# A change to a kernel

A Trainium2 kernel in Tile for eight cores. Each change is traced through the code before it is run; then its result is given, and at the end why.

## The inputs

From the reference program:

~~~python
kernel_name = 'mk_macaron_d1_jaxref_r4_38c966'
~~~

The reference program's inputs, by name, type and shape, before any split over the cores:

~~~text
L0_attn_x: bfloat16 [4, 512, 512]
L0_attn_w_in: bfloat16 [2560, 512]
L0_attn_w_out: bfloat16 [512, 512]
L0_ffn_switch_w: bfloat16 [8, 262144]
L0_ffn_switch_b: bfloat16 [8]
L0_ffn_w1: bfloat16 [8, 32, 32]
L0_ffn_b1: bfloat16 [8, 32]
L0_ffn_w2: bfloat16 [8, 32, 32]
L0_ffn_b2: bfloat16 [8, 32]
L0_ffn_w3: bfloat16 [512, 512]
L0_ffn_b3: bfloat16 [512]
~~~

## The kernel

This version passes the check below.

~~~python
import ml_dtypes
import numpy as np
import concourse.bass as bass
from concourse import mybir
from concourse.libnrt import (
    TRN2_NUM_CORES_PER_NODE as NODE,
    PhysicalAddress,
    get_dma_mask_from_physical,
    logical_to_physical_core_id,
)
BF = mybir.dt.bfloat16
F32 = mybir.dt.float32
U32 = mybir.dt.uint32
I32 = mybir.dt.int32
OP = mybir.AluOpType
AF = mybir.ActivationFunctionType
AX = mybir.AxisListType
GROUPS = [list(range(8))]
LN_EPS = 1e-5
RMS_EPS = 1.1920928955078125e-07
def input_shard_spec():
    return {}
def _constants():
    p = np.arange(128)
    ident = np.eye(128)
    same = (p[:, None] % 32 == p[None, :] % 32)
    spread = np.stack([same & (p[:, None] // 32 == c) for c in range(4)], 1).astype(np.float32)
    diag = (p[:, None] % 32 == np.arange(32)[None, :]).astype(np.float32)
    heads = np.zeros((128, 4, 16))
    for j in range(4):
        heads[p, j, 4 * j + p // 32] = 1.0
    cb = np.concatenate(
        [ident, 2 * ident, diag, heads.reshape(128, 64), spread.reshape(128, 512)], 1
    ).astype(ml_dtypes.bfloat16)
    headsT = heads.transpose(2, 1, 0).reshape(16, 512).astype(ml_dtypes.bfloat16)
    batch = (p[:, None] // 32 == np.arange(4)[None, :]).astype(np.float32)
    odd = np.broadcast_to(np.array([[0.0, 1.0]]), (128, 2))
    cf = np.concatenate([ident, batch, odd], 1).astype(np.float32)
    return cb, headsT, cf
def kernel(tc, ins, outs):
    ET = mybir.EngineType
    with tc.manual_schedule(engines={ET.PE, ET.DVE, ET.Activation, ET.SP, ET.Pool}):
        _body(tc, ins, outs)
def _body(tc, ins, outs):
    ET = mybir.EngineType
    nc = tc.nc
    x = ins["L0_attn_x"]
    w_in, w_out = ins["L0_attn_w_in"], ins["L0_attn_w_out"]
    sw, sb = ins["L0_ffn_switch_w"], ins["L0_ffn_switch_b"]
    w1, b1 = ins["L0_ffn_w1"], ins["L0_ffn_b1"]
    w2, b2 = ins["L0_ffn_w2"], ins["L0_ffn_b2"]
    w3, b3 = ins["L0_ffn_w3"], ins["L0_ffn_b3"]
    out = outs[0]
    cb_np, headsT_np, cf_np = _constants()
    cb_d = nc.inline_tensor(cb_np, name="c_bf")
    headsT_d = nc.inline_tensor(headsT_np, name="c_headsT")
    cf_d = nc.inline_tensor(cf_np, name="c_f32")
    with tc.sbuf_pool(name="c", bufs=1) as cp, tc.sbuf_pool(name="w", bufs=2) as wp, tc.psum_pool(
        name="ps", bufs=4
    ) as pp, tc.psum_pool(name="acc", bufs=3) as ap_, tc.psum_pool(name="dm", bufs=1) as dp:
        def ps(dt=F32, shape=(128, 512)):
            return pp.tile(list(shape), dt, name="ps", tag="ps")
        def acc():
            return ap_.tile([128, 512], F32, name="acc", tag="acc")
        zb = cp.tile([128, 512], BF, name="zb")
        nc.vector.memset(zb[:], 0.0)
        dum = dp.tile([128, 512], F32, name="dum")
        def keep_warm(n):
            for _ in range(n):
                nc.tensor.matmul(dum[:], zb[:, 0:128], zb[:], start=True, stop=True)
        mhalf = cp.tile([128, 8], F32, name="mhalf")
        nc.gpsimd.memset(mhalf[:], -0.5)
        econst = cp.tile([128, 8], F32, name="econst")
        nc.gpsimd.memset(econst[:], float(np.e))
        warm = cp.tile([128, 1], F32, name="warm")
        nc.gpsimd.tensor_tensor(warm[:], econst[:, 0:1], mhalf[:, 0:1], OP.pow)
        sw3 = sw[:, :].rearrange("e (s d) -> s e d", d=512)
        xs = [cp.tile([128, 2, 256], BF, name="xs%d" % g) for g in range(2)]
        ws = cp.tile([128, 8, 256], BF, name="ws")
        cf = cp.tile([128, 134], F32, name="cf")
        xr = cp.tile([128, 2, 512], BF, name="xr")
        W = cp.tile([128, 2, 8, 512], BF, name="W")
        def after(i, what):
            tc.add_manual_dep(
                i.ins, what.ins.name, mybir.DependencyInfo(mybir.DependencyClass.Sync, mybir.DependencyReason.DATA),
                reason="loads start behind an exchange")
        x_rows = x[:, :, :].rearrange("b s d -> (b s) d")
        for arm in tc.SwitchCoreId([ET.SP, ET.Activation], n=NODE):
            r = arm.logical % 8
            for g, eng in enumerate((nc.sync, nc.scalar)):
                eng.dma_start(
                    out=xs[g][:],
                    in_=x[2 * g : 2 * g + 2, r * 64 : r * 64 + 64, :].rearrange("b s (h d) -> (s h) b d", h=2))
            nc.sync.dma_start(out=cf[:], in_=cf_d[:, :])
            for h, eng in enumerate((nc.sync, nc.scalar)):
                eng.dma_start(
                    out=ws[:, 4 * h : 4 * h + 4],
                    in_=sw3[r * 64 : r * 64 + 64, 4 * h : 4 * h + 4, :].rearrange("s e (h d) -> (s h) e d", h=2))
            nc.sync.dma_start(out=xr[:], in_=x_rows[r * 256 : r * 256 + 256, :].rearrange("(t p) d -> p t d", p=128))
        nc.scalar.preload_act_table(AF.Sqrt)
        half_sp = nc.sync.partition_id() % 2
        pid = nc.vector.partition_id()
        slot = (pid // 2) * 2
        half = pid % 2
        wn = cp.tile([128, 2, 2, 32], BF, name="wn")
        nc.gpsimd.dma_start(out=wn[:, 0], in_=w1[:, :, :].rearrange("(c e) f d -> (e f) c d", c=2))
        nc.gpsimd.dma_start(out=wn[:, 1], in_=w2[:, :, :].rearrange("(c e) f d -> (e f) c d", c=2))
        rows = cp.tile([1, 2568], BF, name="rows")
        for w, b in enumerate((b1, b2)):
            nc.gpsimd.dma_start(
                out=rows[:, w * 1024 : w * 1024 + 1024].rearrange("o (e h f) -> o e h f", e=8, h=4),
                in_=b[None, :, None, :].broadcast_to([1, 8, 4, 32]))
        C = cp.tile([128, 864], BF, name="C")
        nc.gpsimd.dma_start(out=C[:], in_=cb_d[:, :])
        nc.gpsimd.dma_start(out=rows[:, 2048:2560], in_=b3[None, :])
        nc.gpsimd.dma_start(out=rows[:, 2560:2568], in_=sb[None, :])
        headsT = cp.tile([16, 4, 128], BF, name="headsT")
        nc.gpsimd.dma_start(out=headsT[:].rearrange("p a b -> p (a b)"), in_=headsT_d[:, :])
        b3row, sbrow = rows[:, 2048:2560], rows[:, 2560:2568]
        ident, ident2, DG = C[:, 0:128], C[:, 128:256], C[:, 256:288]
        HEADS = C[:, 288:352].rearrange("p (j h) -> p j h", j=4)
        SPREAD = C[:, 352:864].rearrange("p (e m) -> p e m", e=4)
        identf = cf[:, 0:128]
        W1all = cp.tile([128, 8, 4, 32], BF, name="W1all")
        nc.vector.memset(W1all[:], 0.0)
        W2all = cp.tile([128, 8, 32], BF, name="W2all")
        ball = cp.tile([128, 2, 8], F32, name="ball")
        epst = cp.tile([128, 1], F32, name="epst")
        nc.vector.memset(epst[:], LN_EPS)
        ones1 = cp.tile([1, 128], BF, name="ones1")
        nc.vector.memset(ones1[:], 1.0)
        onesf = cp.tile([128, 128], F32, name="onesf")
        nc.vector.memset(onesf[:], 1.0)
        near = [(i, i + 1) for i in range(1, 8)]
        every = [[cp.tile([128, hi - lo, 512], BF, name="every%d_%d" % (t, lo)) for lo, hi in near] for t in range(2)]
        def diag_logits(pst, nm):
            msk = wp.tile([128, 8, 32], F32, name="msk" + nm)
            nc.vector.tensor_tensor(
                msk[:], pst.rearrange("p (e m) -> p e m", e=8), DG[:, None, :].broadcast_to([128, 8, 32]), OP.mult)
            part = wp.tile([128, 8], F32, name="part" + nm)
            nc.vector.reduce_sum(part[:], msk[:], AX.X)
            return part
        class Exchange:
            def __init__(self, dst):
                self.dst = dst
                self.cm = tc.collective(replica_groups=GROUPS, shared_outs=[dst], sems=1)
                self.cc = self.cm.__enter__()
            def send(self, src):
                (recv,) = self.cc.sems
                inc = self.cc.remote_dma_broadcast_einops(self.dst, src, remote_sem=recv, repeat="R p f -> S p R f")
                self.cc.wait_inc(recv, inc, acquire=[self.dst])
                self.cm.__exit__(None, None, None)
        def transpose_token_tile(src, dst, t, ev):
            pt = ps(BF, (128, 4, 128))
            for j in range(4):
                nc.tensor.transpose(pt[:, j, :], src[:, j * 128 : (j + 1) * 128], ident)
            ev(dst[:, t], pt[:])
        def layernorms(srcs, dst, keep, scale, st, nm, fill, then):
            mv = wp.tile([128, 2, 2], F32, name="mv" + nm)
            rs = wp.tile([128, 2], F32, name="rs" + nm)
            nb = wp.tile([128, 1], F32, name="nb" + nm)
            def tail(t):
                nc.vector.bn_aggr(mv[:, t, :], st[:, t, :])
                nc.gpsimd.tensor_tensor(rs[:, t : t + 1], mv[:, t, 1:2], mhalf[:, 0:1], OP.pow)
            nc.vector.bn_stats(st[:, 0, 0:6], srcs[0])
            nc.scalar.activation(keep[:, 0], srcs[0], AF.Copy, scale=scale)
            tail(0)
            nc.vector.bn_stats(st[:, 1, 0:6], srcs[1])
            nc.vector.scalar_tensor_tensor(nb[:], mv[:, 0, 0:1], -1.0, rs[:, 0:1], OP.mult, OP.mult)
            nc.scalar.activation(dst[:, 0], srcs[0], AF.Identity, bias=nb[:], scale=rs[:, 0:1])
            tail(1)
            fill()
            then(0)
            nc.vector.tensor_scalar(dst[:, 1], srcs[1], mv[:, 1, 0:1], rs[:, 1:2], OP.subtract, OP.mult)
            then(1)
            nc.scalar.activation(keep[:, 1], srcs[1], AF.Copy, scale=scale)
        RW = cp.tile([128, 2, 64], BF, name="RW")
        exs = [cp.tile([128, 8], F32, name="ex%d" % i) for i in range(2)]
        never = "max_index over 8 values"
        def ffn(L, xT, fin_acc, nm, ex, early):
            top = wp.tile([128, 8], F32, name="top" + nm)
            idx = wp.tile([128, 8], U32, name="idx" + nm)
            nc.vector.max(top[:], L[:])
            nc.vector.max_index(idx[:], top[:], L[:])
            dl = wp.tile([128, 7], F32, name="dl" + nm)
            nc.vector.tensor_scalar(dl[:], top[:, 1:8], top[:, 0:1], None, OP.subtract)
            nc.gpsimd.tensor_tensor(ex[:, 1:8], econst[:, 1:8], dl[:], OP.pow)
            early()
            def expert(k, engines):
                return nc.values_load(
                    idx[0:1, k : k + 1], engines=engines, min_val=0, max_val=7, skip_runtime_bounds_check_because=never)
            H = wp.tile([128, 2, 2, 512], BF, name="H" + nm)
            z = wp.tile([128, 2, 512], BF, name="z" + nm)
            W2 = wp.tile([128, 2, 32], BF, name="W2" + nm)
            ei, ev = [], [expert(k, [ET.DVE]) for k in range(2)]
            for t in range(2):
                for k in range(2):
                    hp = ps()
                    if t == 0:
                        ei.append(expert(k, [ET.PE, ET.Activation]))
                    nc.tensor.matmul(
                        hp[:], W1all[:, bass.ds(ei[k], 1)].rearrange("p o h f -> p (o h f)"),
                        xT[:, t].rearrange("p j m -> p (j m)"), start=True, stop=True)
                    nc.scalar.activation(H[:, t, k], hp[:], AF.Gelu, bias=ball[:, 0, bass.ds(ei[k], 1)])
            w2 = [W2all[:, bass.ds(e, 1), :].rearrange("p o d -> p (o d)") for e in ev]
            nc.vector.tensor_copy(W2[:, 0], w2[0])
            nc.vector.tensor_scalar(W2[:, 1], w2[1], ex[:, 1:2], None, OP.mult)
            sm = wp.tile([128, 1], F32, name="sm" + nm)
            nc.vector.reduce_sum(sm[:], ex[:], AX.X)
            b2s = wp.tile([128, 1], F32, name="b2s" + nm)
            nc.vector.scalar_tensor_tensor(
                b2s[:], ball[:, 1, bass.ds(ev[1], 1)], ex[:, 1:2], ball[:, 1, bass.ds(ev[0], 1)], OP.mult, OP.add)
            rsm = wp.tile([128, 1], F32, name="rsm" + nm)
            nc.vector.reciprocal(rsm[:], sm[:])
            b2g = wp.tile([128, 1], F32, name="b2g" + nm)
            nc.vector.tensor_tensor(b2g[:], b2s[:], rsm[:], OP.mult)
            xb = wp.tile([128, 2, 512], BF, name="xb" + nm)
            for t in range(2):
                nc.vector.tensor_scalar(xb[:, t], xT[:, t].rearrange("p j m -> p (j m)"), b2g[:], None, OP.add)
            for t in range(2):
                o = ps()
                for k in range(2):
                    for h in range(4):
                        g = slice(32 * h, 32 * h + 32)
                        nc.tensor.matmul(
                            o[g, :], W2[g, k], H[g, t, k], start=(k == 0), stop=(k == 1), tile_position=(32 * h, 32 * h))
                for q in range(2):
                    m = slice(256 * q, 256 * q + 256)
                    nc.vector.scalar_tensor_tensor(
                        z[:, t, m], o[:, m], rsm[:], xb[:, t, m], OP.mult, OP.add)
            for t in range(2):
                for j in range(4):
                    nc.tensor.matmul(fin_acc[t][:], z[:, t, j * 128 : (j + 1) * 128], w3T[:, j, :], start=False, stop=(j == 3))
        ev1 = cp.tile([128, 8, 8], F32, name="ev1")
        ex1 = Exchange(ev1[:])
        keep_warm(15)
        st2 = cp.tile([128, 4, 2, 6], F32, name="st2")
        for b in range(4):
            nc.vector.bn_stats(st2[:, b, 0, :], xs[b // 2][:, b % 2, :])
        nc.vector.stream_shuffle(st2[:, :, 1, :], st2[:, :, 0, :], [p ^ 1 for p in range(32)])
        mvs = cp.tile([128, 4, 2], F32, name="mvs")
        for b in range(4):
            nc.vector.bn_aggr(mvs[:, b, :], st2[:, b].rearrange("p h s -> p (h s)"))
        sds = cp.tile([128, 4], F32, name="sds")
        nc.scalar.activation(sds[:], mvs[:, :, 1], AF.Sqrt, bias=epst[:])
        BSEL = cp.tile([128, 128], F32, name="BSEL")
        nc.vector.tensor_scalar(BSEL[:], onesf[:], cf[:, bass.ds(128 + pid // 2, 1)], None, OP.mult)
        nc.vector.transpose(out=RW[:, 0, 0:32], in_=wn[:, 0, 0, :])
        rss = cp.tile([128, 4], F32, name="rss")
        nc.vector.reciprocal(rss[:], sds[:])
        nbs = cp.tile([128, 1], F32, name="nbs")
        nbs_i = nc.vector.scalar_tensor_tensor(nbs[:], mvs[:, 3, 0:1], -1.0, rss[:, 3:4], OP.mult, OP.mult)
        after(nc.sync.dma_start(out=W[:, 0, 0:4], in_=sw3[bass.ds(half_sp * 256, 128), 0:4, :]), nbs_i)
        xsn = cp.tile([128, 4, 256], BF, name="xsn")
        nc.scalar.activation(xsn[:, 3, :], xs[1][:, 1, :], AF.Identity, bias=nbs[:], scale=rss[:, 3:4])
        for b in range(3):
            nc.vector.tensor_scalar(xsn[:, b, :], xs[b // 2][:, b % 2, :], mvs[:, b, 0:1], rss[:, b : b + 1], OP.subtract, OP.mult)
        nc.vector.transpose(out=RW[:, 0, 32:64], in_=wn[:, 1, 0, :])
        nc.vector.transpose(out=RW[:, 1, 0:32], in_=wn[:, 0, 1, :])
        nc.vector.transpose(out=RW[:, 1, 32:64], in_=wn[:, 1, 1, :])
        lps = ps()
        for dc in range(8):
            for b in range(4):
                nc.tensor.matmul(
                    lps[32 * b : 32 * b + 32, 0:256], xsn[:, b, dc * 32 : dc * 32 + 32], ws[:, :, dc * 32 : dc * 32 + 32],
                    start=(dc == 0), stop=(dc == 7), tile_position=(0, 32 * b))
        wps = ps(F32, (128, 8, 64))
        for e in range(8):
            nc.tensor.matmul(wps[:, e], SPREAD[:, e % 4], RW[:, e // 4, :], start=True, stop=True)
        for h in range(4):
            nc.scalar.copy(W1all[32 * h : 32 * h + 32, :, h, :], wps[32 * h : 32 * h + 32, :, 0:32])
        nc.scalar.copy(W2all[:], wps[:, :, 32:64])
        a1 = [acc(), acc()]
        for t in range(2):
            nc.tensor.matmul(a1[t][:], ident2, xr[:, t], start=True, stop=False)
            nc.tensor.matmul(a1[t][:], ones1[:], b3row, start=False, stop=False)
        bps = ps()
        for e in range(16):
            nc.tensor.matmul(bps[:, e : e + 1], rows[:, e * 128 : e * 128 + 128], ones1[:, 0:1], start=True, stop=True)
        keep_warm(2)
        sto = cp.tile([128, 2, 6], F32, name="sto")
        mvo = cp.tile([128, 2, 2], F32, name="mvo")
        nc.vector.bn_stats(sto[:, 0, :], xr[:, 0, :])
        part1 = diag_logits(lps[:, 0:256], "1")
        ex1.send(part1[:])
        sbpad = cp.tile([1, 8, 8], BF, name="sbpad")
        nc.gpsimd.memset(sbpad[:], 0.0)
        for r in range(0, 8, 2):
            nc.gpsimd.tensor_copy(sbpad[:, r, :], sbrow)
        dz = cp.tile([128, 4, 256], F32, name="dz")
        nc.gpsimd.memset(dz[:], 0.0)
        Tt = cp.tile([128, 4, 4], F32, name="Tt")
        nc.gpsimd.memset(Tt[:], 1e-6)
        tt = cp.tile([128, 4, 3], F32, name="tt")
        two = cp.tile([128, 1], F32, name="two")
        nc.gpsimd.memset(two[:], 2.0)
        for e in exs:
            nc.gpsimd.memset(e[:, 0:1], 1.0)
        lst = [cp.tile([128, 2, 12], F32, name="lst%d" % i) for i in range(2)]
        for i, e in enumerate((4 * LN_EPS, LN_EPS)):
            nc.gpsimd.memset(lst[i][:], 0.0)
            nc.gpsimd.memset(lst[i][:, :, 8:9], 512 * e)
        nc.vector.bn_stats(sto[:, 1, :], xr[:, 1, :])
        for t in range(2):
            nc.vector.bn_aggr(mvo[:, t, :], sto[:, t, :])
        nc.vector.tensor_copy(ball[:], bps[:, 0:16].rearrange("p (w e) -> p w e", w=2))
        sdo = cp.tile([128, 2], F32, name="sdo")
        nc.scalar.activation(sdo[:], mvo[:, :, 1], AF.Sqrt, bias=epst[:])
        rso = cp.tile([128, 2], F32, name="rso")
        nc.vector.reciprocal(rso[:], sdo[:])
        xn = cp.tile([128, 2, 512], BF, name="xn")
        xT = cp.tile([128, 2, 4, 128], BF, name="xTa")
        nc.scalar.preload_act_table_set("gelu_and_others")
        def normalise(t):
            nc.vector.tensor_scalar(xn[:, t], xr[:, t], mvo[:, t, 0:1], rso[:, t : t + 1], OP.subtract, OP.mult)
        normalise(0)
        normalise(1)
        l1 = ps()
        nc.tensor.matmul(l1[:, 64:72], ones1[:], sbrow, start=True, stop=True)
        nc.tensor.matmul(l1[:, 0:64], BSEL[:], ev1[:].rearrange("p r e -> p (r e)"), start=True, stop=True)
        xT_ev = []
        for t in range(2):
            transpose_token_tile(xn[:, t], xT, t, lambda o, i: xT_ev.append((o, i)))
        nc.scalar.copy(*xT_ev[0])
        keep_warm(2)
        L1 = wp.tile([128, 8], F32, name="L1")
        e1_done = nc.vector.reduce_sum(L1[:], l1[:, 0:72].rearrange("p (r e) -> p e r", e=8), AX.X)
        w3T = cp.tile([128, 4, 512], BF, name="w3T")
        after(nc.sync.dma_start_transpose(out=w3T[:], in_=w3[:, :]), e1_done)
        winT = cp.tile([128, 5, 4, 512], BF, name="winT")
        for n in (3, 1, 2, 0, 4):
            after(nc.sync.dma_start_transpose(out=winT[:, n], in_=w_in[n * 512 : (n + 1) * 512, :]), e1_done)
        woT = cp.tile([128, 4, 512], BF, name="woT")
        after(nc.sync.dma_start_transpose(out=woT[:], in_=w_out[:, :]), e1_done)
        nc.sync.dma_start(out=W[:, 0, 4:8], in_=sw3[bass.ds(half_sp * 256, 128), 4:8, :])
        nc.sync.dma_start(out=W[:, 1], in_=sw3[bass.ds(half_sp * 256 + 128, 128), :, :])
        x1T_ev = []
        ffn(L1, xT, a1, "1", exs[0], lambda: nc.vector.tensor_copy(*xT_ev[1]))
        nc.scalar.preload_act_table_set("sigmoid_and_others")
        xn2 = cp.tile([128, 2, 512], BF, name="xn2")
        x2T = cp.tile([128, 2, 4, 128], BF, name="x2T")
        x1 = cp.tile([128, 2, 512], F32, name="x1")
        a2 = [acc(), None]
        def inject2():
            keep_warm(3)
            nc.tensor.matmul(a2[0][:], identf, x1[:, 0], start=True, stop=False)
        layernorms(
            [a1[0][:], a1[1][:]], xn2, x1, 0.5, lst[0], "b", inject2,
            lambda t: transpose_token_tile(xn2[:, t], x2T, t, nc.vector.tensor_copy if t else nc.scalar.copy))
        def pair(n, h):
            b = ps(F32, (128, 2, 256))
            for jj in range(2):
                j = 2 * h + jj
                for d in range(4):
                    nc.tensor.matmul(
                        b[:, jj], winT[:, n, d, j * 128 : (j + 1) * 128], x2T[:, :, d, :], start=(d == 0), stop=(d == 3))
            return b
        def big(dt, nm):
            return cp.tile([128, 4, 256], dt, name=nm)
        aa = big(F32, "aa")
        kk, vv, kv = big(BF, "kk"), big(BF, "vv"), big(BF, "kv")
        qq, sq, gt, ng = big(BF, "qq"), big(BF, "sq"), big(BF, "gt"), big(BF, "ng")
        Pc, Pf, uu, hh = big(BF, "Pc"), big(BF, "Pf"), big(BF, "uu"), big(BF, "hh")
        gq, vg, yy = big(BF, "gq"), big(BF, "vg"), big(BF, "yy")
        S = [slice(0, 2), slice(2, 4)]
        fl = "p j m -> p (j m)"
        ch = "p j (c s) -> p (j c) s"
        evc = cp.tile([128, 8, 4], F32, name="evc")
        ms = cp.tile([128, 32], F32, name="ms")
        yb = cp.tile([128, 32], F32, name="yb")
        ybu = cp.tile([128, 32], I32, name="ybu")
        t2 = cp.tile([128, 32], F32, name="t2")
        rib = cp.tile([128, 2, 16], BF, name="rib")
        ssp = ps()
        def rsqrt_pieces():
            yield nc.vector.tensor_scalar(ms[:], ssp[:, 0:32], 1.0 / 32, RMS_EPS, OP.mult, OP.add)
            yield nc.vector.tensor_scalar(ybu[:], ms[:].bitcast(I32), 1, None, OP.logical_shift_right)
            yield nc.vector.tensor_scalar(yb[:].bitcast(I32), ybu[:], -1.0, float(0x5F3759DF), OP.mult, OP.add)
            for it in range(2):
                yield nc.vector.tensor_tensor(t2[:], yb[:], yb[:], OP.mult)
                yield nc.vector.scalar_tensor_tensor(t2[:], t2[:], -0.5, ms[:], OP.mult, OP.mult)
                dst = yb[:] if it < 1 else rib[:].rearrange("p t h -> p (t h)")
                yield nc.vector.scalar_tensor_tensor(dst, t2[:], 1.5, yb[:], OP.add, OP.mult)
        rsq = rsqrt_pieces()
        def p_a(h):
            pa = pair(3, h)
            nc.scalar.activation(aa[:, S[h]], pa[:], AF.Sigmoid, bias=two[:])
        def prefix(h):
            nc.vector.tensor_scalar(aa[:, S[h]], aa[:, S[h]], 0.6, 0.9995, OP.max, OP.min)
            nc.vector.tensor_scalar(
                dz[:, S[h]].rearrange(ch, c=4)[:, :, 0], aa[:, S[h]].rearrange(ch, c=4)[:, :, 0], 1e6, None, OP.mult)
            nc.vector.tensor_tensor_scan(
                Pc[:, S[h]].rearrange(fl), aa[:, S[h]].rearrange(fl), dz[:, S[h]].rearrange(fl), 0.0, OP.mult, OP.max)
        def full_prefix(h):
            tot = Pc[:, S[h]].rearrange("p j (c s) -> p j c s", c=4)[:, :, 0:3, 63]
            nc.gpsimd.tensor_scalar(tt[:, S[h]], tot, 1e-6, None, OP.mult)
            for c in range(3):
                nc.gpsimd.tensor_tensor(Tt[:, S[h], c + 1], Tt[:, S[h], c], tt[:, S[h], c], OP.mult)
            nc.gpsimd.tensor_tensor(
                Pf[:, S[h]].rearrange("p j (c s) -> p j c s", c=4), Pc[:, S[h]].rearrange("p j (c s) -> p j c s", c=4),
                Tt[:, S[h], :, None].broadcast_to([128, 2, 4, 64]), OP.mult)
        def head_sums():
            for t in range(2):
                for j in range(4):
                    nc.tensor.matmul(
                        ssp[:, t * 16 : t * 16 + 16], sq[:, j, t * 128 : (t + 1) * 128], HEADS[:, j, :],
                        start=(j == 0), stop=(j == 3))
        def p_kv(h):
            pk = pair(1, h)
            nc.scalar.activation(kk[:, S[h]], pk[:], AF.Tanh)
            pv = pair(2, h)
            nc.scalar.copy(vv[:, S[h]], pv[:])
        def p_q(h):
            pq = pair(0, h)
            nc.scalar.activation(sq[:, S[h]], pq[:], AF.Square)
            nc.scalar.copy(qq[:, S[h]], pq[:])
        def kv_product(h):
            nc.vector.tensor_tensor(kv[:, S[h]], kk[:, S[h]], vv[:, S[h]], OP.mult)
        def update(j):
            nc.vector.scalar_tensor_tensor(uu[:, j], Pc[:, j], 1.0, kv[:, j], OP.min, OP.mult)
        def scan(j):
            nc.vector.tensor_tensor_scan(hh[:, j], aa[:, j], uu[:, j], 0.0, OP.mult, OP.add)
        p_a(0)
        p_a(1)
        prefix(0)
        p_kv(0)
        prefix(1)
        kv_product(0)
        p_q(0)
        full_prefix(0)
        full_prefix(1)
        nc.gpsimd.tensor_copy(evc[:, 0, 0:1], winT[:, 4, 0, 0:1])
        nc.gpsimd.tensor_copy(evc[:, 0, 0:1], woT[:, 0, 0:1])
        ex2 = Exchange(evc[:])
        for j in range(2):
            update(j)
            scan(j)
        p_q(1)
        pk = pair(1, 1)
        nc.scalar.activation(kk[:, S[1]], pk[:], AF.Tanh)
        head_sums()
        pv = pair(2, 1)
        nc.scalar.copy(vv[:, S[1]], pv[:])
        for _ in range(7):
            next(rsq)
        kv_product(1)
        next(rsq)
        update(2)
        next(rsq)
        scan(2)
        update(3)
        scan(3)
        hl = cp.tile([128, 4], F32, name="hl")
        nc.vector.tensor_copy(hl[:], hh[:, :, 255])
        def p_g(h):
            pg = pair(4, h)
            nc.scalar.activation(gt[:, S[h]], pg[:], AF.Sigmoid)
            nc.scalar.activation(ng[:, S[h]], pg[:], AF.Sigmoid, scale=-1.0)
        p_g(0)
        nc.gpsimd.tensor_tensor(qq[:, S[0]], qq[:, S[0]], gt[:, S[0]], OP.mult)
        p_g(1)
        ex2.send(hl[:])
        rT = ps(BF, (128, 2, 128))
        for t in range(2):
            nc.tensor.transpose(rT[0:16, t, :], rib[:, t, :], ident)
        a2[1] = acc()
        nc.tensor.matmul(a2[1][:], identf, x1[:, 1], start=True, stop=False)
        riT = cp.tile([16, 256], BF, name="riT")
        nc.scalar.copy(riT[:], rT[0:16].rearrange("p t m -> p (t m)"))
        rpb = cp.tile([128, 2, 4, 128], BF, name="rpb")
        for t in range(2):
            rp = ps(F32, (128, 4, 128))
            for j in range(4):
                nc.tensor.matmul(rp[:, j], headsT[:, j, :], riT[:, 128 * t : 128 * t + 128], start=True, stop=True)
            nc.scalar.copy(rpb[:, t], rp[:])
        nc.scalar.preload_act_table_set("gelu_and_others")
        def wo(src, t, js, stop=False):
            for j in js:
                nc.tensor.matmul(
                    a2[t][:], src[:, j, t * 128 : (t + 1) * 128], woT[:, j, :], start=False, stop=(stop and j == 3))
        def v_gate(h):
            nc.vector.tensor_tensor(vg[:, S[h]], vv[:, S[h]], ng[:, S[h]], OP.mult)
            for t in range(2):
                wo(vg, t, (2 * h, 2 * h + 1))
        T = [slice(0, 128), slice(128, 256)]
        car = cp.tile([128, 4], F32, name="car")
        def q_gate(t):
            nc.vector.tensor_tensor(gq[:, :, T[t]], qq[:, :, T[t]], rpb[:, t], OP.mult)
        def carry_in():
            nc.vector.tensor_scalar(
                car[:], evc[:, bass.ds(slot, 1), :].rearrange("p o f -> p (o f)"), cf[:, bass.ds(132 + half, 1)], None, OP.mult)
            nc.gpsimd.tensor_tensor(Pf[:, :, T[1]], Pf[:, :, T[1]], car[:, :, None].broadcast_to([128, 4, 128]), OP.mult)
            for j in range(4):
                nc.vector.scalar_tensor_tensor(
                    hh[:, j, T[0]], Pf[:, j, T[0]], car[:, j : j + 1], hh[:, j, T[0]], OP.mult, OP.add)
        v_gate(0)
        nc.vector.tensor_tensor(qq[:, S[1]], qq[:, S[1]], gt[:, S[1]], OP.mult)
        v_gate(1)
        carry_in()
        keep_warm(2)
        q_gate(0)
        for t in range(2):
            if t:
                nc.vector.tensor_tensor(hh[:, :, T[t]], hh[:, :, T[t]], Pf[:, :, T[t]], OP.add)
                q_gate(1)
            nc.vector.tensor_tensor(yy[:, :, T[t]], hh[:, :, T[t]], gq[:, :, T[t]], OP.mult)
            wo(yy, t, range(4), True)
        xn3 = cp.tile([128, 2, 512], BF, name="xn3")
        x2 = cp.tile([128, 2, 512], F32, name="x2")
        lp2 = ps()
        def logits2(t):
            for dc in range(16):
                q = dc % 4
                nc.tensor.matmul(
                    lp2[32 * q : 32 * q + 32, 0:256], xn3[:, t, dc * 32 : dc * 32 + 32], W[:, t, :, dc * 32 : dc * 32 + 32],
                    start=(t == 0 and dc < 4), stop=(t == 1 and dc >= 12), tile_position=(0, 32 * q))
        ev2 = cp.tile([128, 8, 8], F32, name="ev2")
        ex3 = Exchange(ev2[:])
        a3 = [acc(), None]
        def inject3():
            keep_warm(1)
            nc.tensor.matmul(a3[0][:], ones1[:], b3row, start=True, stop=False)
            nc.tensor.matmul(a3[0][:], identf, x2[:, 0], start=False, stop=False)
        layernorms([a2[0][:], a2[1][:]], xn3, x2, 2.0, lst[1], "c", inject3, logits2)
        part2 = diag_logits(lp2[:, 0:256], "2")
        ex3.send(part2[:])
        l2 = ps()
        nc.tensor.matmul(l2[:, 0:64], ones1[:], sbpad[:].rearrange("p r e -> p (r e)"), start=True, stop=False)
        x3T = cp.tile([128, 2, 4, 128], BF, name="x3T")
        for t in range(2):
            transpose_token_tile(xn3[:, t], x3T, t, nc.scalar.copy)
        a3[1] = acc()
        nc.tensor.matmul(a3[1][:], identf, x2[:, 1], start=True, stop=False)
        nc.tensor.matmul(l2[:, 0:64], onesf[:], ev2[:].rearrange("p r e -> p (r e)"), start=False, stop=True)
        nc.tensor.matmul(a3[1][:], ones1[:], b3row, start=False, stop=False)
        keep_warm(1)
        L2 = wp.tile([128, 8], F32, name="L2")
        nc.vector.reduce_sum(
            L2[:], l2[:, 0:64].rearrange("p (r e) -> p r e", e=8)[:, bass.ds(slot, 2), :].rearrange("p r e -> p e r"), AX.X)
        ffn(L2, x3T, a3, "2", exs[1], lambda: None)
        fin = cp.tile([128, 2, 512], BF, name="fin")
        nc.scalar.activation(fin[:, 0], a3[0][:], AF.Copy, scale=0.5)
        nc.vector.tensor_scalar(fin[:, 1], a3[1][:], 0.5, None, OP.mult)
        o_rows = out[:, :, :].rearrange("b s d -> (b s) d").rearrange("(r t p) d -> t p r d", t=2, p=128)
        with tc.collective(replica_groups=GROUPS, shared_outs=[e[:] for es in every for e in es], sems=14) as cc:
            for arm in tc.SwitchCoreId([ET.Pool, ET.SP, ET.Activation], n=NODE):
                rank = arm.logical % 8
                to = logical_to_physical_core_id(arm.logical - rank, arm.node_id_4, trn_type="TRN2")
                pa = PhysicalAddress.from_phys(to)
                if rank:
                    mask = get_dma_mask_from_physical(arm.pa.phys, to)
                    g = [lo <= rank < hi for lo, hi in near].index(True)
                    for t in range(2):
                        cc.remote_dma(
                            every[t][g][:, rank - near[g][0], :], fin[:, t], remote_sem=cc.sems[7 * t + g], pid=pa.pnc,
                            routing_id=pa.rid, dma_engine_mask=mask)
                else:
                    cc.wait_entry_barrier(synchronizes=[])
                    for t in range(2):
                        for g, (lo, hi) in enumerate(near):
                            n = sum(
                                bin(get_dma_mask_from_physical(
                                    logical_to_physical_core_id(arm.logical + r, arm.node_id_4, trn_type="TRN2"), to)).count("1")
                                for r in range(lo, hi))
                            cc.wait_inc(cc.sems[7 * t + g], n, acquire=[every[t][g][:]])
                    for t in range(2):
                        nc.sync.dma_start(out=o_rows[t, :, 0, :], in_=fin[:, t])
                    for t in range(2):
                        for r in range(1, 8):
                            (nc.sync if r % 2 else nc.scalar).dma_start(out=o_rows[t, :, r, :], in_=every[t][r - 1][:, 0])
~~~

## The check

Each version is built for the chip and then run in the instruction-level simulator with its race detector on. The run must end, and the outputs must be finite and agree with the reference within bounds. A version can fail by a data race, a semaphore race, a deadlock, NaN or inf, wrong values, a read of memory that it has not written, or a refusal by the build. The simulator fills memory that was never written with NaN and refuses most reads of bytes that still belong to an earlier tile. Tile gives a tile its slot at its first write; tiles of one tag take their slots in the order in which the code first writes them, while other ready work may be reordered; a deadlock over slots is found when the kernel is built.

## Change 1, to the kernel above

~~~diff
--- before.py
+++ after.py
@@ -435,20 +435,13 @@
         for j in range(2):
             update(j)
             scan(j)
+        p_kv(1)
+        kv_product(1)
         p_q(1)
-        pk = pair(1, 1)
-        nc.scalar.activation(kk[:, S[1]], pk[:], AF.Tanh)
-        head_sums()
-        pv = pair(2, 1)
-        nc.scalar.copy(vv[:, S[1]], pv[:])
-        for _ in range(7):
-            next(rsq)
-        kv_product(1)
-        next(rsq)
         update(2)
-        next(rsq)
         scan(2)
         update(3)
+        next(rsq)
         scan(3)
         hl = cp.tile([128, 4], F32, name="hl")
         nc.vector.tensor_copy(hl[:], hh[:, :, 255])
@@ -457,27 +450,16 @@
             nc.scalar.activation(gt[:, S[h]], pg[:], AF.Sigmoid)
             nc.scalar.activation(ng[:, S[h]], pg[:], AF.Sigmoid, scale=-1.0)
         p_g(0)
+        head_sums()
         nc.gpsimd.tensor_tensor(qq[:, S[0]], qq[:, S[0]], gt[:, S[0]], OP.mult)
         p_g(1)
         ex2.send(hl[:])
-        rT = ps(BF, (128, 2, 128))
-        for t in range(2):
-            nc.tensor.transpose(rT[0:16, t, :], rib[:, t, :], ident)
-        a2[1] = acc()
-        nc.tensor.matmul(a2[1][:], identf, x1[:, 1], start=True, stop=False)
-        riT = cp.tile([16, 256], BF, name="riT")
-        nc.scalar.copy(riT[:], rT[0:16].rearrange("p t m -> p (t m)"))
-        rpb = cp.tile([128, 2, 4, 128], BF, name="rpb")
-        for t in range(2):
-            rp = ps(F32, (128, 4, 128))
-            for j in range(4):
-                nc.tensor.matmul(rp[:, j], headsT[:, j, :], riT[:, 128 * t : 128 * t + 128], start=True, stop=True)
-            nc.scalar.copy(rpb[:, t], rp[:])
-        nc.scalar.preload_act_table_set("gelu_and_others")
         def wo(src, t, js, stop=False):
             for j in js:
                 nc.tensor.matmul(
                     a2[t][:], src[:, j, t * 128 : (t + 1) * 128], woT[:, j, :], start=False, stop=(stop and j == 3))
+        a2[1] = acc()
+        nc.tensor.matmul(a2[1][:], identf, x1[:, 1], start=True, stop=False)
         def v_gate(h):
             nc.vector.tensor_tensor(vg[:, S[h]], vv[:, S[h]], ng[:, S[h]], OP.mult)
             for t in range(2):
@@ -493,9 +475,28 @@
             for j in range(4):
                 nc.vector.scalar_tensor_tensor(
                     hh[:, j, T[0]], Pf[:, j, T[0]], car[:, j : j + 1], hh[:, j, T[0]], OP.mult, OP.add)
+        for _ in range(2):
+            next(rsq)
         v_gate(0)
+        next(rsq)
         nc.vector.tensor_tensor(qq[:, S[1]], qq[:, S[1]], gt[:, S[1]], OP.mult)
+        for _ in range(3):
+            next(rsq)
         v_gate(1)
+        for _ in range(2):
+            next(rsq)
+        rT = ps(BF, (128, 2, 128))
+        for t in range(2):
+            nc.tensor.transpose(rT[0:16, t, :], rib[:, t, :], ident)
+        riT = cp.tile([16, 256], BF, name="riT")
+        nc.scalar.copy(riT[:], rT[0:16].rearrange("p t m -> p (t m)"))
+        rpb = cp.tile([128, 2, 4, 128], BF, name="rpb")
+        for t in range(2):
+            rp = ps(F32, (128, 4, 128))
+            for j in range(4):
+                nc.tensor.matmul(rp[:, j], headsT[:, j, :], riT[:, 128 * t : 128 * t + 128], start=True, stop=True)
+            nc.scalar.copy(rpb[:, t], rp[:])
+        nc.scalar.preload_act_table_set("gelu_and_others")
         carry_in()
         keep_warm(2)
         q_gate(0)
~~~

### Trace

1. The diff, hunk by hunk.
 - Hunk 1: `p_kv(1)` and `kv_product(1)` move ahead of `p_q(1)`. The inline `pk`/`pv` code, `head_sums()` and the three places that advanced `rsq` (7 + 1 + 1) go away. One `next(rsq)` now stands between `update(3)` and `scan(3)`. Touched, among others: PSUM tag "ps", `kk`, `vv`, `kv`, `sq`, `ssp`, `ms`.
 - Hunk 2: `head_sums()` now follows `p_g(0)`. The `rT`/`riT`/`rpb` block and the gelu preload leave this place. `a2[1] = acc()` and its inject go below the definition of `wo`.
 - Hunk 3: `next(rsq)` runs 2, 1, 3 and 2 times around the two `v_gate` calls. The `rT`/`riT`/`rpb` block and the preload follow, ahead of `carry_in()`.

2. Hunk 1, the k and v moves. `p_kv(1)` issues `pair(1, 1)`, Tanh into `kk[:, 2:4]`, `pair(2, 1)` and a copy into `vv[:, 2:4]`, the same four pieces as the inline code. `kv_product(1)` reads those slices after their writes. `update(2)` then reads `kv[:, 2]` and `Pc[:, 2]`; `prefix(1)` wrote the latter. Every producer is traced before its reader, so these moves close.

3. Pieces of `rsq`. The generator yields `ms`, `ybu`, `yb`, and then 3 per trip for 2 trips: 3 + 6 = 9. The removed calls number 7 + 1 + 1 = 9. The new ones number 1 + 2 + 1 + 3 + 2 = 9. The last piece, which writes `rib`, is the ninth, before `nc.tensor.transpose(rT[0:16, t, :], rib[:, t, :], ident)`. The count agrees and `rib` is complete by then.

4. Which piece runs where? A generator body runs nothing until its first `next`, so the first call issues `nc.vector.tensor_scalar(ms[:], ssp[:, 0:32], 1.0 / 32, RMS_EPS, ...)`. That first call now stands between `update(3)` and `scan(3)`. Who has written `ssp[:, 0:32]` by that line?
 - `ssp = ps()` only names a tile; a slot comes with the first write.
 - The sole writer is `head_sums()`, with matmuls into `ssp[:, t * 16 : t * 16 + 16]`: columns 0 to 15 for t = 0, 16 to 31 for t = 1.
 - `head_sums()` is now called after `p_g(0)`, which comes after `scan(3)` and the `hl` copy.
 In the old order `head_sums()` came before the first of the seven calls. Now the read of all 32 columns is traced with no earlier write of that tile.

5. Could dependency tracking still put the matmuls first? The dependency follows trace order: a write traced after a read is held back by that read, not the reverse. The kernel also runs its five engines under `tc.manual_schedule`. No printed line, such as an `add_manual_dep`, orders the `ms` instruction behind `head_sums()`. The read therefore precedes the only write of `ssp`. At that point the tile has no data of its own: its bytes are either never written or belong to an earlier "ps" tile. How the builder words a read of a tile without a slot is not in the printed lines.

6. Does a later piece repair `ms`? Pieces 2 and 3 go from `ms` to `ybu` to `yb`, and the Newton trips read `ms` again. Nothing recomputes `ms` after `head_sums()`. The head sums are thus never consumed, and `rib`, `riT`, `rpb` and `gq` all carry the bad value. Even a permissive run would give NaN or wrong numbers.

7. Hunk 2. `head_sums()` reads `sq` for all four j; `p_q(0)` and `p_q(1)` are both earlier, so that closes. `a2[1]` gets its slot at the inject with `start=True`, before any `wo` matmul with `start=False`. Tag "acc" has 3 buffers; `a1[0]`, `a1[1]` and `a2[0]` come first, and `a2[1]` reuses `a1[0]`'s slot, whose last readers are in `layernorms`. No circular wait appears.

8. Hunk 3. PE runs the `vg` matmuls ahead of the `rT` transposes. DVE runs `v_gate` and then the remaining pieces, none of which waits on `rT` or `rpb`. `q_gate(0)` reads `rpb` after both ScalarE copies. The tag "ps" order is `rT`, `rp`, `rp`, each drained by a ScalarE copy, so no deadlock. `riT` and `rpb` keep their shapes. VectorE reads only one PSUM operand in `ms`, so that operand is legal.

9. Weighing. The moves in steps 2, 7 and 8 hold. Step 4 is certain on every schedule: the first `rsq` piece reads `ssp` one block too early. It is met before its NaN can reach an output. The forecast is a read of memory that was never written or still belongs to another tile, with a refusal at build the less likely form.

Verdict before the run: it reads memory that it has not written, or goes out of bounds (chance of passing: 3 in 100).

### Result

The version read memory that it had not written, or went out of bounds.

~~~text
concourse.bass_interp.WorkerFailure: Worker process crashed during simulation: 1 (exit code 1), 2 (exit code 1), 3 (exit code 1), 4 (exit code 1), 5 (exit code 1), 6 (exit code 1), 7 (exit code 1), 8 (exit code 1)
Worker 1 raised RuntimeError: Attempt to read data for psum tensor ps_1268 (id: 19) accessed memory that's potentially conflicting with
- ps_1345 (line 62, id: 25)
(The other workers' errors are in this exception's `raised`, and on stderr.)
~~~

## Trying a fix

Step 4 found this: the first `next(rsq)` reads `ssp`, likely ps_1268 (id 19), before `head_sums()` writes it; ps_1345 (id 25) is likely a "ps" tile using those bytes. That piece must follow `head_sums()`; moving it keeps the change's matmul order.

~~~diff
--- before.py
+++ after.py
@@ -442,5 +442,4 @@
         scan(2)
         update(3)
-        next(rsq)
         scan(3)
         hl = cp.tile([128, 4], F32, name="hl")
@@ -476,5 +475,5 @@
                 nc.vector.scalar_tensor_tensor(
                     hh[:, j, T[0]], Pf[:, j, T[0]], car[:, j : j + 1], hh[:, j, T[0]], OP.mult, OP.add)
-        for _ in range(2):
+        for _ in range(3):
             next(rsq)
         v_gate(0)
~~~

The first piece now follows all eight `head_sums()` matmuls, so `ms` reads written columns. The pieces number 3 + 1 + 3 + 2 = 9, and `rib` is complete before its transposes. The new cost is that `ssp` holds one of four "ps" slots while `pair(4, 1)` uses another; `rT` and both `rp` tiles come after the `ms` read. No circular wait appears. A second fault hidden in the reordered exchange or accumulation remains possible, but its operands are all produced earlier. Chance of passing: 94 in 100.

The patched version passed the check.

The run confirms that taking the first piece after `head_sums()` cures the fault; the patched version was not run on a chip. The patch gives up only the piece between `update(3)` and `scan(3)`, so no `rsq` piece fills that place. The other place to mend is the `head_sums()` call, which could stand after `p_q(1)` and before `update(2)`.

## Why change 1 failed

The deciding rule comes from the code and the stated check: a tile must be written before it is read, and a write traced later cannot feed an earlier read. In the passing kernel, `head_sums()` stood before the first of all nine `next(rsq)` calls. A chip would be harmed too (not run): `ms` would be computed from foreign PSUM data and never recomputed.

The trace in hindsight. Step 4 decided it. The count of nine in step 3 holds in the failing version, 1 + 2 + 1 + 3 + 2, and in the patched version, 3 + 1 + 3 + 2.

Step 8 is false in "DVE runs `v_gate` and then the remaining pieces". Of the eight pieces left after the first, two precede `v_gate(0)`, four fall between the two gates and two follow `v_gate(1)`; its conclusion about waits is unaffected.

Step 5 left open how the tool would word the read. The result settles that: the program was built, and the simulation refused the read as conflicting with another PSUM tile. Step 6's NaN or wrong numbers remain not run.

To carry over. When a change moves a generator's steps or the call that fills its input, find which `next` issues the first read of that tile and check that the tile's writer is traced before it. A matching count of steps does not show this.
